# A change to a kernel

A Trainium2 kernel in raw Bass. Each change is traced through the code before it is run; then its result is given, and at the end why.

## The inputs

The reference program's inputs, by name, type and shape:

~~~text
L0_attn_x: float32 [4, 256, 256]
L0_attn_norm1_w: float32 [256]
L0_attn_left_W: float32 [256, 256]
L0_attn_left_b: float32 [256]
L0_attn_right_W: float32 [256, 256]
L0_attn_right_b: float32 [256]
L0_attn_conv_w: float32 [4, 256]
L0_attn_conv_b: float32 [256]
L0_attn_ga_W: float32 [256, 256]
L0_attn_ga_b: float32 [256]
L0_attn_gx_W: float32 [256, 256]
L0_attn_gx_b: float32 [256]
L0_attn_a_param: float32 [256]
L0_attn_out_W: float32 [256, 256]
L0_attn_out_b: float32 [256]
L0_attn_norm2_w: float32 [256]
L0_attn_up1_W: float32 [256, 768]
L0_attn_up1_b: float32 [768]
L0_attn_up2_W: float32 [256, 768]
L0_attn_up2_b: float32 [768]
L0_attn_down_W: float32 [768, 256]
L0_attn_down_b: float32 [256]
L0_ffn_gate_w: float32 [256, 8]
L0_ffn_w1: float32 [8, 256, 1024]
L0_ffn_b1: float32 [8, 1024]
L0_ffn_w2: float32 [8, 1024, 256]
L0_ffn_b2: float32 [8, 256]
L0_c: float32 [4, 256]
L0_wmod: float32 [256, 1536]
~~~

## The kernel

This version passes the check below. Parts that the changes do not touch are left out, as marked.

~~~python
from contextlib import ExitStack
import concourse.bass as bass
from concourse import mybir
ALU = mybir.AluOpType
ACT = mybir.ActivationFunctionType
F32 = mybir.dt.float32
F32R = mybir.dt.float32r
I32 = mybir.dt.int32
BF16 = mybir.dt.bfloat16
P = 128
HT = 512
CAP = 320
class Order:
    def __init__(self):
        self.filled, self.drained, self.at, self.next = [0] * 8, [0] * 8, {}, 0
    def take(self, key, drains=1, bank=None):
        b = self.next if bank is None else bank
        self.next = (b + 1) % 8
        self.filled[b] += 1
        self.at[key] = (b, self.filled[b], self.drained[b])
        self.drained[b] += drains
    def loop(self, key, bank):
        self.at[key] = (bank, self.filled[bank], self.drained[bank])
class Steps:
    def __init__(self, engine, sem):
        self.engine, self.sem, self.n = engine, sem, 0
    def mark(self, ins):
        ins.then_inc(self.sem, 1)
        self.n += 1
        return self.n
    def need(self, n):
        self.engine.wait_ge(self.sem, n)
    def link(self, ins):
        self.need(self.mark(ins))
def adaln_block(nc, I, out):
    B, S, D = I["L0_attn_x"].shape
    H = I["L0_attn_left_W"].shape[1]
    F = I["L0_attn_up1_W"].shape[1]
    _, E = I["L0_ffn_gate_w"].shape
    FE = I["L0_ffn_w1"].shape[2]
    T = B * S
    NH = T // HT
    TT = T // P
    TH = HT // P
    BH = HT // S
    KD, KH, KF, KE = D // P, H // P, F // P, FE // P
    TAPS = I["L0_attn_conv_w"].shape[0]
    PAD = TAPS - 1
# ... lines 49 to 57 left out
    order = Order()
    for key in ["cT", "mod_a", ("xh", 0, 0), ("xh", 0, 1), ("ms", 0), "vec", ("rb", 0), ("xh", 1, 0), ("xh", 1, 1)]:
        order.take(key, drains=2 if key[0] in ("xh", "rb") else 1)
    def take_side(side, hf):
        for m in range(KH):
            order.take((side, hf, m), drains=2 if side == "right" else 1)
# ... lines 64 to 66 left out
    order.take(("rb", 1), drains=2)
# ... lines 68 to 71 left out
    def take_out(hf):
        for dt in range(KD):
            order.take(("out", hf, dt))
# ... lines 75 to 77 left out
    for key in ["mod_b", "gb", "b1"]:
        order.take(key)
    take_gates(1)
# ... lines 81 to 86 stand in the diff
    def take_down(hf):
        for dt in range(KD):
            order.take(("down", hf, dt))
    def take_x2t(hf):
        for p in range(2):
            order.take(("x2t", hf, p), drains=2)
    def take_xh2(hf):
        for dt in range(KD):
            order.take(("xh2", hf, dt), drains=2)
# ... lines 96 to 98 left out
    def take_h2t(hf):
        for p in range(2):
            order.take(("h2t", hf, p))
# ... lines 102 to 107 left out
    order.take(("ms2", 1))
    take_up(0, 3)
    order.take(("rb2", 1), drains=2)
    take_up(0, 4)
    for dt in range(KD):
        order.take(("xr", 1, dt))
    take_up(0, 5)
    take_up(1, 0)
    take_down(0)
# ... lines 117 to 139 stand in the diff
    for j in range(4):
        order.loop(("s1", j), j)
        order.loop(("rest", j), 4 + j)
    ctx = ExitStack()
    with ctx:
        sem = lambda n: ctx.enter_context(nc.semaphore(n))
        bank = [ctx.enter_context(nc.psum_tensor(f"bank{b}", [P, HT], F32)) for b in range(8)]
        filled = [sem(f"bank_filled{b}") for b in range(8)]
        drained = [sem(f"bank_drained{b}") for b in range(8)]
        SA, CA, GA, SB, CB, GB = range(6)
        top = [(nc.sbuf_base + 31) // 32 * 32]
        def at(name, off, shape, dt=F32):
# ... lines 152 to 156 left out
        def new(name, shape, dt=F32):
            n = 4
            for s in shape:
                n *= s
            return at(name, region(n), shape, dt)
        ident = new("ident", [P])
# ... lines 163 to 167 left out
        mod = new("mod", [2 * 5, B])
# ... lines 169 to 172 left out
        gate_w = new("gate_w", [KD, E])
        b2_row = new("b2_row", [D])
        stat = new("stat", [TT, 6])
        mv = new("mv", [TT, 2])
        std = new("std", [TT])
        rstd = new("rstd", [TT])
        rms = new("rms", [2, TH])
        rinv = new("rinv", [2, TH])
        before = new("before", [E, E])
        earlier, all_ones = new("earlier", [P], BF16), new("all_ones", [P], BF16)
        sel_16 = new("sel_16", [TT, E], BF16)
        slot_base = new("slot_base", [E])
        overflow = new("overflow", [1], I32)
        slot_a, slot_b = new("slot_a", [TT], I32), new("slot_b", [TT], I32)
        EXTRA = E + 2
        DX = D + EXTRA
        blank = new("blank", [(CAP + P - 1) // P, EXTRA])
# ... lines 190 to 195 stand in the diff
        o_n = top[0]
        n_hi = new("n_hi", [KD, T], F32R)
        n_lo = new("n_lo", [KD, T], F32R)
# ... lines 199 to 202 left out
        raw_a = new("raw_a", [len(first), KD, D])
# ... lines 204 to 221 left out
        HB = HT * 4
# ... lines 223 to 239 left out
        xhat2 = at("xhat2", o_t + 10 * HB, [TH, D])
# ... lines 241 to 246 left out
        w1_hi, w1_lo, w2_hi, w2_lo = [], [], [], []
# ... lines 248 to 272 left out
        ones = small[:, 0:1]
# ... lines 274 to 276 left out
        def M(which, dt, b):
            return mod[:, 2 * which + dt, b:b + 1]
# ... lines 279 to 284 left out
        vec_in, c_in, ffn_in = sem("vec_in"), sem("c_in"), sem("ffn_in")
# ... lines 286 to 293 left out
        mv_done, std_done, xhat_done = sem("mv_done"), sem("std_done"), sem("xhat_done")
# ... lines 295 to 300 left out
        x2_done = sem("x2_done")
        h2_hi, h2_lo = sem("h2_hi"), sem("h2_lo")
        top_done, exp_done = sem("top_done"), sem("exp_done")
# ... lines 304 to 315 left out
        w1_hi_done, w1_lo_done, w2_hi_done, w2_lo_done = sem("w1_hi_done"), sem("w1_lo_done"), sem("w2_hi_done"), sem("w2_lo_done")
        raw1_in, raw2_in = sem("raw1_in"), sem("raw2_in")
        e1_hi_done, e1_lo_done = sem("e1_hi_done"), sem("e1_lo_done")
        e2_hi_done, e2_lo_done = sem("e2_hi_done"), sem("e2_lo_done")
        eg_hi_done, eg_lo_done = sem("eg_hi_done"), sem("eg_lo_done")
        stored = sem("stored")
# ... lines 322 to 327 stand in the diff
            return ((m[0], n[0]), (m[0], n[1]), (m[1], n[0]))
        x_rows = nc.dram_tensor("x_rows", (E * T, DX), F32, kind="Internal").ap()
        gb_table = nc.dram_tensor("gb_table", (B, D), F32, kind="Internal").ap()
# ... lines 331 to 341 left out
        def _(sp):
# ... lines 343 to 369 left out
            sp.dma_start(by_expert[:, 0:CAP, 0:D],
                         xr[0:CAP].rearrange("(e c) d -> e c d", e=1).to_broadcast([E, CAP, D])).then_inc(rows_filled, 16)
            sp.dma_start(out_rows[T:T + CAP], xr[0:CAP]).then_inc(spare_in, 16)
            sp.wait_ge(blank_done, 2)
            for k in range(ST):
                n = P if k < ST - 1 else LAST
                sp.dma_start(by_expert[:, k * P:k * P + n, D:DX].rearrange("e p d -> p e d"),
                             blank[0:n, k:k + 1, :].to_broadcast([n, E, EXTRA])).then_inc(blank_in, 16)
# ... lines 378 to 380 left out
            sp.dma_start(gb_table, c_row[0:B, :]).then_inc(table_in, 16)
            sp.wait_ge(table_in, 16)
            sp.dma_start(gbb[:].rearrange("p b d -> p (b d)"),
                         gb_table.rearrange("(o b) d -> o (b d)", o=1).to_broadcast([P, B * D])).then_inc(gbb_in, 16)
# ... lines 385 to 438 left out
        def _(pe):
            def begin(key):
                b, _, need = order.at[key]
                if need:
                    pe.wait_ge(drained[b], need)
                return b, bank[b]
            def end(ins, b):
                ins.then_inc(filled[b], 1)
            def until_drained(key, times=1):
                b, _, before_ = order.at[key]
                pe.wait_ge(drained[b], before_ + times)
# ... lines 450 to 492 left out
            pe.wait_ge(xhat_done, 1)
# ... lines 494 to 501 left out
            pe.wait_ge(xhat_done, 2)
# ... lines 503 to 516 left out
            def side(name, n, hf):
                until_drained(("rb", hf), 2)
# ... lines 519 to 521 left out
            def stay_busy(key, w, n):
                b, ps = begin(key)
                for k in range(n):
                    ins = nc.tensor.matmul(ps[:], w[:, 0:P], w[:, 0:HT], start=True, stop=True)
                end(ins, b)
# ... lines 527 to 553 left out
            b, ps = begin("gb")
            for k in range(KD):
                ins = nc.tensor.matmul(ps[0:B, 0:D], cT[:, k, :], wmod_gb[:, k, :], start=(k == 0), stop=(k == KD - 1))
            end(ins, b)
            pe.wait_ge(ffn_in, 16 * 3)
            transposes("b1", lambda j: rows_e[0:E * KE, :], 1, E * KE)
            gates(1)
            pe.wait_ge(a_in[4], 16)
# ... lines 562 to 567 stand in the diff
                pe.wait_ge(n_lo_done, KD * (hf + 1))
                product(("up1", hf, m), wm(0, KD)(m), split_of(n_hi, n_lo, hf), KD)
                product(("up2", hf, m), wm(1, KD)(m), split_of(n_hi, n_lo, hf), KD)
            def down(hf, dts=range(KD)):
                wm_ready(3)
                pe.wait_ge(v_hi_done, KF * (hf + 1))
                pe.wait_ge(v_lo_done, KF * (hf + 1))
                for dt in dts:
                    product(("down", hf, dt), wm(2, KF)(dt), split_of(v_hi, v_lo, hf), KF)
            def to_tokens(key, hf, src):
                for p in range(2):
                    b, ps = begin((key, hf, p))
                    for q in range(2):
                        for dt in range(KD):
# ... lines 582 to 603 stand in the diff
                sel = sel_16
                b, ps = begin(("places", hf))
                t0 = hf * TH
                nc.tensor.matmul(ps[:, 0:TH * E], earlier[:], sel[:, t0:t0 + TH, :].rearrange("p t e -> p (t e)"), start=True, stop=False)
                nc.tensor.matmul(ps[:, TH * E:(TH + 1) * E], all_ones[:], sel[:, t0 + TH - 1, :], start=False, stop=False)
                for t in range(t0 + TH - 1):
                    a = max(t + 1 - t0, 0)
                    n = TH + 1 - a
                    ins = nc.tensor.matmul(ps[:, a * E:(a + n) * E].rearrange("p (t e) -> p t e", e=E), all_ones[:],
# ... lines 613 to 619 stand in the diff
                end(ins, b)
            def second_biases(hf):
                until_drained(("cwT", hf))
                for p in range(2):
                    b, ps = begin(("b2", hf, p))
                    for q in range(2):
                        t = hf * TH + 2 * p + q
                        ins = nc.tensor.matmul(ps[:, q * D:(q + 1) * D], cwT[0:E, t * P:(t + 1) * P], b2_row[0:E, :], start=True, stop=True)
                    end(ins, b)
# ... lines 629 to 637 left out
            x_blocks("xr", 1, x_tok)
            up(0, 5)
            up(1, 0)
# ... lines 641 to 665 stand in the diff
            def all_experts():
                pe.wait_ge(h2_hi, NH * KD)
                pe.wait_ge(h2_lo, NH * KD)
# ... lines 669 to 699 left out
            def first_layer(e):
                s = e % 2
                pe.wait_ge(w1_hi_done, e + 1)
# ... lines 703 to 743 left out
        def _(act):
            def full(key):
                b, n, _ = order.at[key]
                act.wait_ge(filled[b], n)
                return b, bank[b]
            def until_drained(key, times=1):
                b, _, before_ = order.at[key]
                act.wait_ge(drained[b], before_ + times)
# ... lines 752 to 762 left out
            def ln_root(n):
                hf = (n - 1) % NH
                act.wait_ge(mv_done, n)
                nc.scalar.activation(std[:, hf * TH:(hf + 1) * TH], mv[:, hf * TH:(hf + 1) * TH, 1], ACT.Sqrt,
                                     bias=eps_ln).then_inc(std_done, 1)
# ... lines 768 to 782 left out
            act.dma_start(rows_e[0:E * KE, :], I["L0_ffn_b1"].rearrange("e (k p) -> (e k) p", p=P)).then_inc(ffn_in, 16)
            act.dma_start(gate_w[:], packed(I["L0_ffn_gate_w"])).then_inc(ffn_in, 16)
            act.dma_start(b2_row[0:E, :], I["L0_ffn_b2"]).then_inc(ffn_in, 16)
# ... lines 786 to 791 left out
            until_drained("vec")
            act.wait_ge(lru_done, 1)
            def right(hf, m):
                n = hf * KH + m
                b, ps = full(("right", hf, m))
                nc.scalar.activation(rbuf[:, n, :, PAD:], ps[:].rearrange("p (b s) -> p b s", b=BH), ACT.Identity,
                                     bias=C("right_b", m)).then_inc(drained[b], 1)
                nc.scalar.activation(u[:, m, hs[hf]], ps[:], ACT.Identity, bias=lru[:, 7, m:m + 1],
                                     scale=C("conv_w", PAD * KH + m)).then_inc(drained[b], 1)
            def left(hf):
                for m in range(KH):
                    b, ps = full(("left", hf, m))
                    nc.scalar.activation(gel[:, m, hs[hf]], ps[:], ACT.Gelu, bias=C("left_b", m)).then_inc(drained[b], 1)
            def gate_functions(hf, m):
                for g, bias in enumerate(("ga_b", "gx_b")):
                    b, ps = full(("gate", hf, m, g))
                    nc.scalar.activation(tmp[:, 4 * g + hf * KH + m, :], ps[:], ACT.Sigmoid, bias=C(bias, m)).then_inc(drained[b], 1)
            def decays(hf):
                for k in range(hf * KH, (hf + 1) * KH):
                    m = k % KH
                    until_drained(("gate", hf, m, 0))
                    nc.scalar.activation(tmp[:, 8 + k, :], tmp[:, k, :], ACT.Exp, scale=lru[:, 5, m:m + 1]).then_inc(lru_out, 1)
                    act.wait_ge(lru_out, 2 * k + 1)
                    nc.scalar.activation(tmp[:, k, :], tmp[:, k, :], ACT.Tanh, scale=lru[:, 6, m:m + 1]).then_inc(lru_out, 1)
# ... lines 816 to 819 left out
            def keep_x(hf):
                for dt in range(KD):
                    b, ps = full(("xr", hf, dt))
                    nc.scalar.activation(xT[:, dt, hs[hf]], ps[:], ACT.Copy).then_inc(drained[b], 1)
# ... lines 824 to 843 left out
            def v_hi_of(n):
                until_drained(("up2", n // KF, n % KF))
                nc.scalar.activation(v_hi[:, n % KF, hs[n // KF]], v_tile[n % 4], ACT.Copy).then_inc(v_hi_done, 1)
            def up_gelu(n):
                b, ps = full(("up1", n // KF, n % KF))
                if n >= 4:
                    until_drained(("up2", (n - 4) // KF, (n - 4) % KF))
                nc.scalar.activation(g_tile[n % 4], ps[:], ACT.Gelu, bias=C("up1_b", n % KF)).then_inc(drained[b], 1)
                if n >= 1:
                    v_hi_of(n - 1)
            def keep_x2(hf):
                for p in range(2):
                    until_drained(("x2t", hf, p))
                    b, ps = full(("x2t", hf, p))
                    nc.scalar.activation(x2_tok[:, hf * TH + 2 * p:hf * TH + 2 * p + 2, :], ps[:].rearrange("p (q d) -> p q d", q=2),
                                         ACT.Copy).then_inc(drained[b], 1)
            def keep_h2(hf):
# ... lines 861 to 869 stand in the diff
                nc.scalar.activation(cwT[0:E, hs[hf]], ps[0:E, :], ACT.Copy).then_inc(drained[b], 1)
            def keep_biases(hf):
                for p in range(2):
                    b, ps = full(("b2", hf, p))
                    nc.scalar.activation(biases[:, hf * TH + 2 * p:hf * TH + 2 * p + 2, :], ps[:].rearrange("p (q d) -> p q d", q=2),
                                         ACT.Copy).then_inc(drained[b], 1)
            def w1_hi_of(e):
                act.wait_ge(raw1_in, (e + 1) * 16)
                nc.scalar.activation(w1_hi[e % 2][:], e_raw1[:].rearrange("p (k n) -> p k n", k=KD), ACT.Copy).then_inc(w1_hi_done, 1)
# ... lines 879 to 881 left out
            for n in range(NH * KF):
# ... lines 883 to 893 left out
                if n == KF:
                    w1_hi_of(0)
                if n == KF + 3:
                    ln_root(3)
# ... lines 898 to 912 stand in the diff
            def all_experts():
                b, n, _ = order.at[("busy", 2)]
                act.wait_ge(filled[b], n)
                for hf in range(NH):
                    for dt in range(KD):
                        nc.scalar.activation(n_hi[:, dt, hs[hf]], hT[:, dt, hs[hf]], ACT.Copy).then_inc(h2_hi, 1)
                act.wait_ge(rest_done, TT // 2)
                with act.Fori(0, E) as e:
# ... lines 921 to 924 left out
                    for n in range(NH * KE):
# ... lines 926 to 929 left out
                        nc.scalar.activation(g_raw[:, n % 4, :], bank[b][:], ACT.Gelu,
                                             bias=b1_now[:, f:f + 1]).then_inc(drained[b], 1)
# ... lines 932 to 936 left out
            def x_hi(e):
                for dt in range(KD):
                    b, base, _ = order.at[("rest", dt)]
                    act.wait_ge(filled[b], e + base + 1)
                    nc.scalar.activation(xe_hi[e % 2][:, dt, :], bank[b][:, 0:CAP], ACT.Copy).then_inc(xe_hi_done, 1)
            def own_gelu(e, f):
# ... lines 943 to 947 left out
                nc.scalar.activation(own_raw[:, f % 4, :], bank[b][:, 0:CAP], ACT.Gelu, bias=b1c[:, g:g + 1]).then_inc(drained[b], 1)
# ... lines 949 to 970 left out
        def _(dve):
            st = Steps(dve, dve_step)
            def full(key):
                b, n, _ = order.at[key]
                dve.wait_ge(filled[b], n)
                return b, bank[b]
            def until_drained(key, times=1):
                b, _, before_ = order.at[key]
                dve.wait_ge(drained[b], before_ + times)
# ... lines 980 to 986 left out
            dve.sem_inc(g_free, 4)
# ... lines 988 to 1038 left out
            def modulate(key, hf, scale, shift):
                for dt in range(KD):
                    b, ps = full((key, hf, dt))
                    for q in range(BH):
                        bb = hf * BH + q
                        nc.vector.tensor_scalar(hT[:, dt, bb * S:(bb + 1) * S], ps[:, q * S:(q + 1) * S],
                                                M(scale, dt, bb), M(shift, dt, bb), ALU.mult, ALU.add).then_inc(drained[b], 1)
# ... lines 1046 to 1050 left out
            def rms_inverse(key, hf, n):
                until_drained(key)
                nc.vector.reciprocal(rinv[:, hf, :], rms[:, hf, :]).then_inc(rinv_done, 1)
            def rms_apply(key, hf, src, w):
                b, ps = full(key)
                for dt in range(KD):
                    until_drained((src[0], hf, dt), src[1])
                for dt in range(KD):
                    ins = nc.vector.scalar_tensor_tensor(out=xn[:, dt, hs[hf]], in0=hT[:, dt, hs[hf]], scalar=C(w, dt), in1=ps[:],
                                                         op0=ALU.mult, op1=ALU.mult)
                    ins.then_inc(drained[b], 1)
                until_drained(key, 2)
            def rms_lo(key, hf, n):
                b, _, _ = order.at[key]
                for dt in range(KD):
                    dve.wait_ge(n_hi_done, KD * (n - 1) + dt + 1)
                    ins = nc.vector.tensor_tensor(n_lo[:, dt, hs[hf]], xn[:, dt, hs[hf]], n_hi[:, dt, hs[hf]].bitcast(F32), ALU.subtract)
                    ins.then_inc(n_lo_done, 1)
            rms_inverse(("ms", 0), 0, 1)
            ln_apply(x_tiles(1), xhat, 2).then_inc(xhat_done, 1)
            until_drained("vec")
# ... lines 1072 to 1075 left out
            nc.vector.tensor_tensor(lru[:, 7, :], lru[:, 0, :], cols[:, row["conv_b"]:row["conv_b"] + KH], ALU.add).then_inc(lru_done, 1)
            def conv(n):
                hf, m = n // KH, n % KH
                until_drained(("right", hf, m), 2)
                for k in range(PAD):
                    ins = nc.vector.scalar_tensor_tensor(
# ... lines 1082 to 1092 left out
            def m_lo(n):
                dve.wait_ge(wm_hi_done, len(done_m) + 1)
                nc.vector.tensor_tensor(wm_lo[:, n], raw_m[:, n], wm_hi[:, n].bitcast(F32), ALU.subtract).then_inc(wm_lo_done, 1)
# ... lines 1096 to 1107 left out
            def inputs(hf):
                for k in range(hf * KH, (hf + 1) * KH):
                    until_drained(("gate", hf, k % KH, 1))
                    last = st.mark(nc.vector.tensor_tensor(u_of(k), u[:, k % KH, hs[k // KH]], tmp[:, 4 + k, :], ALU.mult))
                return last
            def recur(k):
# ... lines 1114 to 1121 left out
                until_drained(("left", k // KH, k % KH))
                nc.vector.tensor_tensor(y_all[:, k % KH, hs[k // KH]], gel[:, k % KH, hs[k // KH]], u_of(k), ALU.mult).then_inc(y_done, 1)
            def x1_of(hf):
                for dt in range(KD):
                    b, ps = full(("out", hf, dt))
                    nc.vector.scalar_tensor_tensor(out=hT[:, dt, hs[hf]], in0=ps[:], scalar=C("out_b", dt), in1=hT[:, dt, hs[hf]],
                                                   op0=ALU.add, op1=ALU.add).then_inc(drained[b], 1)
            ready = inputs(0)
            conv(2)
            conv(3)
# ... lines 1132 to 1138 stand in the diff
            nc.vector.tensor_copy(b1c[:], ps[:, 0:E * KE]).then_inc(drained[b], 1)
            st.need(ready)
            recur(0)
# ... lines 1142 to 1151 left out
            bounded(c_row[0:B, :], bound_tmp[0:B, 0, :], bound_tmp[0:B, 1, :])
            dve.sem_inc(gb_bounded, 1)
            def v_of(n):
                hf, m = n // KF, n % KF
                until_drained(("up1", hf, m))
                b, ps = full(("up2", hf, m))
                if n >= 4:
# ... lines 1159 to 1166 stand in the diff
                    until_drained(("down", hf, dt))
                    for q in range(BH):
                        bb = hf * BH + q
                        xs = xT[:, dt, bb * S:(bb + 1) * S]
                        ins = nc.vector.scalar_tensor_tensor(out=xs, in0=tmp[:, 2 + dt, q * S:(q + 1) * S], scalar=M(GA, dt, bb), in1=xs,
                                                             op0=ALU.mult, op1=ALU.add)
                        ins.then_inc(x2_done if q else x2_half, 1)
            def x2_tiles(hf):
                tiles = []
                for p in range(2):
                    b, ps = full(("x2t", hf, p))
                    tiles += [(hf * TH + 2 * p + q, ps[:, q * D:(q + 1) * D]) for q in range(2)]
                return tiles
            def second_norm(hf):
                tiles = x2_tiles(hf)
                ln_apply(tiles, xhat2, hf + 3, [order.at[("x2t", hf, p)][0] for p in range(2)], first=hf * TH)
# ... lines 1183 to 1202 stand in the diff
                beats = rank_tmp[:, 0:half].rearrange("p (t e o) -> p t e o", t=TH, e=E)
                ties = rank_tmp[:, half:2 * half].rearrange("p (t e o) -> p t e o", t=TH, e=E)
                st.mark(nc.vector.tensor_tensor(beats, other, mine, ALU.is_gt))
                st.link(nc.vector.tensor_tensor(ties, other, mine, ALU.is_equal))
                dve.wait_ge(ident_done, 3)
                st.link(nc.vector.tensor_tensor(ties, ties, before[:].rearrange("p (t e) o -> p t e o", t=1).to_broadcast([P, TH, E, E]), ALU.mult))
                st.link(nc.vector.tensor_tensor(beats, beats, ties, ALU.add))
                rank = rt[:, 2, ts, :]
                st.link(nc.vector.tensor_reduce(rank, beats, mybir.AxisListType.X, ALU.add))
# ... lines 1212 to 1218 stand in the diff
                nc.vector.tensor_tensor(rt[:, 5, ts, :], rt[:, 3, ts, :], across(big[:, ts]), ALU.mult).then_inc(top_done, 1)
            def slots(hf):
                ts = slice(hf * TH, (hf + 1) * TH)
                b, ps = full(("places", hf))
                if hf == NH - 1:
                    most = small[:, 32:33]
                    st.link(nc.vector.tensor_reduce(most, ps[:, TH * E:(TH + 1) * E], mybir.AxisListType.X, ALU.max))
                    nc.vector.tensor_scalar(overflow[:], most, float(CAP), None, ALU.is_gt).then_inc(overflow_done, 1)
                slot, sel = rt[:, 7, ts, :], rt[:, 6, ts, :]
                st.need(slot_base_ready)
                nc.vector.tensor_tensor(slot, ps[:, 0:TH * E].rearrange("p (t e) -> p t e", e=E),
                                        slot_base[:].rearrange("p (t e) -> p t e", t=1).to_broadcast([P, TH, E]), ALU.add).then_inc(drained[b], 1)
                until_drained(("places", hf))
                st.link(nc.vector.tensor_tensor(slot, slot, sel, ALU.mult))
                st.mark(nc.vector.tensor_reduce(high[:, ts], slot, mybir.AxisListType.X, ALU.max))
                st.link(nc.vector.tensor_reduce(both[:, ts], slot, mybir.AxisListType.X, ALU.add))
                nc.vector.scalar_tensor_tensor(out=slot_a[:, ts], in0=both[:, ts], scalar=-1.0, in1=high[:, ts], op0=ALU.add, op1=ALU.subtract).then_inc(slots_done, 1)
                nc.vector.tensor_scalar(slot_b[:, ts], high[:, ts], -1.0, None, ALU.add).then_inc(slots_done, 1)
            def w1_lo_of(e):
                dve.wait_ge(w1_hi_done, e + 1)
                nc.vector.tensor_tensor(w1_lo[e % 2][:], e_raw1[:].rearrange("p (k n) -> p k n", k=KD), w1_hi[e % 2][:].bitcast(F32),
                                        ALU.subtract).then_inc(w1_lo_done, 1)
            def w2_lo_of(e):
                dve.wait_ge(w2_hi_done, e + 1)
                nc.vector.tensor_tensor(w2_lo[e % 2][:], e_raw2[:].rearrange("p (k n) -> p k n", k=KE), w2_hi[e % 2][:].bitcast(F32),
# ... lines 1244 to 1249 stand in the diff
                    rms_inverse(("ms2", 1), 1, 4)
                if n == 3:
                    rms_apply(("rb2", 1), 1, ("out", 1), "norm2_w")
                    m_lo(2)
                if n == 4:
                    rms_lo(("rb2", 1), 1, 2)
            until_drained(("xr", 0, 0))
# ... lines 1257 to 1282 stand in the diff
                    until_drained(("b2", hf, k))
                    until_drained(("h2t", hf, k))
                    until_drained(("x2t", hf, 1), 2)
                    if p == 0:
                        dve.wait_ge(gbb_in, 16)
                    g = gbb[:, 2 * p * P // S:2 * p * P // S + 1, :].to_broadcast([P, 2, D])
                    bits = biases[:, 2 * p:2 * p + 2, :]
                    st.link(nc.vector.tensor_tensor(bits, bits, h2_rows[:, 2 * p:2 * p + 2, 0:D], ALU.add))
                    st.link(nc.vector.tensor_tensor(bits, bits, g, ALU.mult))
                    nc.vector.tensor_tensor(x2_tok[:, 2 * p:2 * p + 2, :], x2_tok[:, 2 * p:2 * p + 2, :], bits, ALU.add).then_inc(rest_done, 1)
# ... lines 1293 to 1295 left out
            with dve.If(ov == 0):
                def x_lo(e):
                    for dt in range(KD):
                        b, base, _ = order.at[("rest", dt)]
                        dve.wait_ge(xe_hi_done, e * KD + dt + 1)
                        nc.vector.tensor_tensor(xe_lo[e % 2][:, dt, :], bank[b][:, 0:CAP], xe_hi[e % 2][:, dt, :].bitcast(F32), ALU.subtract).then_inc(xe_lo_done, 1)
                def own_lo_of(e, f):
                    dve.wait_ge(own_hi_done, e * KE + f + 1)
                    nc.vector.tensor_tensor(own_lo[e % 2][:, f, :], own_raw[:, f % 4, :], own_hi[e % 2][:, f, :].bitcast(F32), ALU.subtract).then_inc(own_lo_done, 1)
                def keep_y(e, k):
# ... lines 1306 to 1313 left out
                    nc.vector.scalar_tensor_tensor(out=y_tok[e % 2][0:n, k, :], in0=bank[b][0:n, 0:D], scalar=meta[0:n, e, k, e:e + 1],
                                                   in1=gb_rows[e % 2][0:n, k, :], op0=ALU.mult, op1=ALU.mult).then_inc(drained[b], 1)
# ... lines 1316 to 1332 left out
            with dve.Else():
                st.n = at_branch
                nc.vector.memset(acc[:], 0.0).then_inc(acc_turn, 1)
                for hf in range(NH):
                    for dt in range(KD):
                        dve.wait_ge(h2_hi, hf * KD + dt + 1)
                        nc.vector.tensor_tensor(n_lo[:, dt, hs[hf]], hT[:, dt, hs[hf]], n_hi[:, dt, hs[hf]].bitcast(F32), ALU.subtract).then_inc(h2_lo, 1)
                with dve.Fori(0, E) as e:
                    for n in range(NH * KE):
                        hf, f = n // KE, n % KE
                        dve.wait_ge(eg_hi_done, e * NH * KE + n + 1)
                        nc.vector.tensor_tensor(g_lo[:, f, hs[hf]], g_raw[:, n % 4, :], g_hi[:, f, hs[hf]].bitcast(F32), ALU.subtract).then_inc(eg_lo_done, 1)
                        dve.wait_ge(eg_lo_done, e * NH * KE + n + 1)
                        dve.sem_inc(g_free, 1)
                    for t8 in range(TT):
# ... lines 1348 to 1350 left out
                        nc.vector.scalar_tensor_tensor(out=acc[:, t8, :], in0=bank[b][:, 0:D], scalar=rt[:, 5, t8, bass.ds(e, 1)],
                                                       in1=acc[:, t8, :], op0=ALU.mult, op1=ALU.add).then_inc(drained[b], 1)
                        dve.wait_ge(drained[b], e * (TT // 4) + before_ + t8 // 4 + 1)
                        dve.sem_inc(acc_turn, 1)
                for t in range(TT):
                    st.link(nc.vector.tensor_tensor(acc[:, t, :], acc[:, t, :], gbb[:, t * P // S, :], ALU.mult))
                    nc.vector.tensor_tensor(acc[:, t, :], acc[:, t, :], x2_tok[:, t, :], ALU.add).then_inc(acc_done, 1)
        @block.gpsimd
        def _(pool):
            hs = [slice(h * HT, (h + 1) * HT) for h in range(NH)]
            load_vectors(pool, names[1::2], vec2_in)
            nc.gpsimd.memset(ident[:], 0.0).then_inc(ident_done, 1)
# ... lines 1363 to 1377 left out
            def until_drained(key, times=1):
                b, _, before_ = order.at[key]
                pool.wait_ge(drained[b], before_ + times)
            def lo(dst, whole, hi, done):
                nc.gpsimd.tensor_tensor(dst, whole, hi.bitcast(F32), ALU.subtract).then_inc(done, 1)
# ... lines 1383 to 1385 left out
            nc.gpsimd.iota(marks[:, :, D + E + 1:DX], [[1, TT // (S // P)], [0, S // P]], base=0, channel_multiplier=0).then_inc(marks_done, 1)
            for n in range(NH * KF):
                hf, m = n // KF, n % KF
                pool.wait_ge(v_hi_done, n + 1)
                lo(v_lo[:, m, hs[hf]], v_tile[n % 4], v_hi[:, m, hs[hf]], v_lo_done)
            def scatter(t, slots_, done):
                nc.gpsimd.indirect_dma_start(x_rows, bass.IndirectOffsetOnAxis(ap=slots_[:, t:t + 1], axis=0), h2_rows[:, t, :], None).then_inc(done, 16)
# ... lines 1393 to 1399 stand in the diff
                pool.wait_ge(slots_done, 2 * hf + 2)
                for j in range(TH):
# ... lines 1402 to 1410 left out
            with pool.If(ov == 0):
# ... lines 1412 to 1422 left out
                def add_y(e):
                    if e >= 1:
                        pool.wait_ge(y_added[(e - 1) % 2], 16 * ST * ((e - 1) // 2 + 1))
                    for k, n in spans:
                        b, _, before_ = order.at[("rest", 2 + k % 2)]
                        pool.wait_ge(drained[b], before_ + e * (1 if k % 2 else 2) + k // 2 + 1)
                        nc.gpsimd.indirect_dma_start(out_rows, bass.IndirectOffsetOnAxis(ap=ids[0:n, e, k, E:E + 1], axis=0),
                                                     y_tok[e % 2][0:n, k, :], None, compute_op=ALU.add).then_inc(y_added[e % 2], 16)
# ... lines 1431 to 1460 left out
~~~

## The check

Each version is built for the chip and then run in the instruction-level simulator with its race detector on. The run must end, and the outputs must be finite and agree with the reference within bounds. A version can fail by a data race, a semaphore race, a deadlock, NaN or inf, wrong values, a read of memory that it has not written, or a refusal by the build. The simulator fills memory that was never written with NaN and refuses most reads of bytes that still belong to an earlier tile.

## Change 1, to the kernel above

~~~diff
--- before.py
+++ after.py
@@ -81,6 +81,7 @@
     take_out(0)
     order.take(("ms2", 0))
     order.take(("rb2", 0), drains=2)
+    order.take("gate_sums")
     def take_up(hf, m):
         order.take(("up1", hf, m))
         order.take(("up2", hf, m))
@@ -117,23 +118,25 @@
     take_up(1, 1)
     take_up(1, 2)
     take_x2t(0)
+    order.take(("logits", 0))
     take_up(1, 3)
     take_up(1, 4)
     take_up(1, 5)
     take_xh2(0)
     order.take(("down", 1, 0))
-    order.take(("logits", 0), drains=2)
     take_h2t(0)
+    order.take(("places", 0))
     order.take(("down", 1, 1))
-    order.take(("places", 0))
+    take_x2t(1)
+    order.take(("logits", 1))
     order.take(("cwT", 0))
-    take_x2t(1)
+    order.take(("busy", 1), drains=0, bank=3)
+    order.take(("xh2", 1, 0), drains=2, bank=3)
+    order.take(("xh2", 1, 1), drains=2)
+    order.take(("places", 1))
+    order.take(("h2t", 1, 0))
+    order.take(("h2t", 1, 1), bank=1)
     take_biases(0)
-    order.take(("busy", 1), drains=0)
-    take_xh2(1)
-    order.take(("logits", 1), drains=2)
-    take_h2t(1)
-    order.take(("places", 1))
     order.take(("cwT", 1))
     take_biases(1)
     order.take(("busy", 2), drains=0)
@@ -190,6 +193,9 @@
         lru = new("lru", [8, KH])
         a_col = new("a_col", [KH])
         rt = new("rt", [9, TT, E])
+        gate_by_batch, shift_by_batch = [rt[:, n].rearrange("p t e -> p (t e)").rearrange("p (k b e) -> p k b e", k=KD, b=B) for n in (4, 8)]
+        gate_sums = new("gate_sums", [2, B, E])
+        centred = new("centred", [TH])
         o_xT = top[0]
         xT = new("xT", [KD, T])
         hT = new("hT", [KD, T])
@@ -322,6 +328,7 @@
         dve_step, pool_step = sem("dve_step"), sem("pool_step")
         acc_done = sem("acc_done")
         g_free, acc_turn = sem("g_free"), sem("acc_turn")
+        gates_scaled, centred_done = sem("gates_scaled"), sem("centred_done")
         bias_done, gb_bounded, gbb_in = sem("bias_done"), sem("gb_bounded"), sem("gbb_in")
         abs_done, x2_half = sem("abs_done"), sem("x2_half")
         def three(m, n):
@@ -562,6 +569,13 @@
             out_products(0)
             mean_square2(0)
             spread2(0)
+            pe.wait_ge(gates_scaled, 2)
+            b, ps = begin("gate_sums")
+            for g, w in enumerate((gate_by_batch, shift_by_batch)):
+                for dt in range(KD):
+                    ins = nc.tensor.matmul(ps[:, g * B * E:(g + 1) * B * E], ones.to_broadcast([P, P]), w[:, dt].rearrange("p b e -> p (b e)"),
+                                           start=(g == 0 and dt == 0), stop=(g == 1 and dt == KD - 1))
+            end(ins, b)
             wm_ready(2)
             def up(hf, m):
                 pe.wait_ge(n_hi_done, KD * (hf + 1))
@@ -582,22 +596,30 @@
                             t = hf * TH + 2 * p + q
                             ins = nc.tensor.transpose(ps[:, q * D + dt * P:q * D + (dt + 1) * P], src[:, dt, t * P:(t + 1) * P], ident[:])
                     end(ins, b)
-            def x2_to_tokens(hf):
-                pe.wait_ge(x2_done, KD * (hf + 1))
-                to_tokens("x2t", hf, xT)
+            def x2_and_logits(hf, dt):
+                pe.wait_ge(x2_done, KD * hf + dt + 1)
+                for p in range(2):
+                    b, ps = begin(("x2t", hf, p)) if dt == 0 else (order.at[("x2t", hf, p)][0], bank[order.at[("x2t", hf, p)][0]])
+                    for q in range(2):
+                        t = hf * TH + 2 * p + q
+                        ins = nc.tensor.transpose(ps[:, q * D + dt * P:q * D + (dt + 1) * P], xT[:, dt, t * P:(t + 1) * P], ident[:])
+                    if dt == KD - 1:
+                        end(ins, b)
+                b, ps = begin(("logits", hf)) if dt == 0 else (order.at[("logits", hf)][0], bank[order.at[("logits", hf)][0]])
+                for j in range(TH):
+                    t = hf * TH + j
+                    ins = nc.tensor.matmul(ps[:, j * E:(j + 1) * E], xT[:, dt, t * P:(t + 1) * P], gate_by_batch[:, dt, t * P // S, :],
+                                           start=(dt == 0 and j == 0), stop=(dt == KD - 1 and j == TH - 1))
+                if dt == KD - 1:
+                    end(ins, b)
             def xhat2_blocks(hf):
                 pe.wait_ge(xhat_done, hf + 3)
                 for dt in range(KD):
                     transposes(("xh2", hf, dt), lambda j: xhat2[:, j, dt * P:(dt + 1) * P], TH, P)
-            def logits(hf):
-                b, ps = begin(("logits", hf))
+            def h2_to_tokens(hf):
                 for dt in range(KD):
                     until_drained(("xh2", hf, dt), 2)
-                    for j in range(TH):
-                        t = hf * TH + j
-                        ins = nc.tensor.matmul(ps[:, j * E:(j + 1) * E], hT[:, dt, t * P:(t + 1) * P], gate_w[:, dt, :],
-                                               start=(dt == 0 and j == 0), stop=(dt == KD - 1 and j == TH - 1))
-                end(ins, b)
+                to_tokens("h2t", hf, hT)
             def places(hf):
                 pe.wait_ge(consts2_done, 3)
                 pe.wait_ge(sel_done, hf + 1)
@@ -613,7 +635,7 @@
                                            sel[:, t:t + 1, :].to_broadcast([P, n, E]), start=False, stop=(t == t0 + TH - 2))
                 end(ins, b)
             def turn_weights(hf):
-                pe.wait_ge(top_done, 2 * hf + 2)
+                pe.wait_ge(top_done, 3 * hf + 3)
                 b, ps = begin(("cwT", hf))
                 for j in range(TH):
                     ins = nc.tensor.transpose(ps[0:E, j * P:(j + 1) * P], rt[:, 5, hf * TH + j, :], ident[:])
@@ -641,25 +663,25 @@
             down(0)
             up(1, 1)
             up(1, 2)
-            x2_to_tokens(0)
+            for dt in range(KD):
+                x2_and_logits(0, dt)
             up(1, 3)
             up(1, 4)
             up(1, 5)
             xhat2_blocks(0)
             down(1, [0])
-            logits(0)
-            to_tokens("h2t", 0, hT)
+            h2_to_tokens(0)
+            places(0)
             down(1, [1])
-            places(0)
+            x2_and_logits(1, 0)
             turn_weights(0)
-            x2_to_tokens(1)
-            second_biases(0)
+            x2_and_logits(1, 1)
             pe.wait_ge(w1_hi_done, 1)
             stay_busy(("busy", 1), w1_hi[0].rearrange("p k n -> p (k n)"), 6)
             xhat2_blocks(1)
-            logits(1)
-            to_tokens("h2t", 1, hT)
             places(1)
+            h2_to_tokens(1)
+            second_biases(0)
             turn_weights(1)
             second_biases(1)
             stay_busy(("busy", 2), w1_hi[0].rearrange("p k n -> p (k n)"), 16)
@@ -861,9 +883,27 @@
                 for p in range(2):
                     b, ps = full(("h2t", hf, p))
                     nc.scalar.activation(h2_rows[:, hf * TH + 2 * p:hf * TH + 2 * p + 2, 0:D], ps[:].rearrange("p (q d) -> p q d", q=2), ACT.Copy).then_inc(drained[b], 1)
+            def modulate2(hf):
+                for dt in range(KD):
+                    b, ps = full(("xh2", hf, dt))
+                    for q in range(BH):
+                        bb = hf * BH + q
+                        nc.scalar.activation(hT[:, dt, bb * S:(bb + 1) * S], ps[:, q * S:(q + 1) * S], ACT.Identity,
+                                             scale=M(CB, dt, bb), bias=M(SB, dt, bb)).then_inc(drained[b], 1)
+            def norm2(hf):
+                act.wait_ge(centred_done, 1)
+                for j in range(TH):
+                    b, ps = full(("x2t", hf, j // 2))
+                    ins = nc.scalar.activation(xhat2[:, j, :], ps[:, j % 2 * D:(j % 2 + 1) * D], ACT.Identity,
+                                               scale=rstd[:, hf * TH + j:hf * TH + j + 1], bias=centred[:, j:j + 1])
+                    if j % 2:
+                        ins.then_inc(drained[b], 1)
+                for p in range(2):
+                    until_drained(("x2t", hf, p))
+                act.sem_inc(xhat_done, 1)
             def numerators(hf):
                 ts = slice(hf * TH, (hf + 1) * TH)
-                until_drained(("logits", hf), 2)
+                act.wait_ge(top_done, 3 * hf + 1)
                 nc.scalar.activation(rt[:, 1, ts, :], rt[:, 0, ts, :], ACT.Exp).then_inc(exp_done, 1)
             def keep_weights(hf):
                 b, ps = full(("cwT", hf))
@@ -898,15 +938,18 @@
                 if n == KF + 4:
                     keep_x2(0)
             v_hi_of(NH * KF - 1)
-            numerators(0)
+            modulate2(0)
             keep_h2(0)
             w2_hi_of(0)
+            numerators(0)
+            ln_root(4)
             keep_weights(0)
-            ln_root(4)
+            norm2(1)
+            modulate2(1)
+            keep_h2(1)
             keep_biases(0)
             keep_x2(1)
             numerators(1)
-            keep_h2(1)
             keep_weights(1)
             keep_biases(1)
             w1_hi_of(1)
@@ -1132,7 +1175,12 @@
             b, ps = full("mod_b")
             nc.vector.tensor_copy(mod[:, 2 * GA:2 * GB, :], ps[:, 2 * GA * B:2 * GB * B].rearrange("p (j b) -> p j b", b=B)).then_inc(drained[b], 1)
             until_drained("mod_b")
-            st.mark(nc.vector.tensor_scalar(mod[:, 2 * CB:2 * CB + 2, :], mod[:, 2 * CB:2 * CB + 2, :], 1.0, None, ALU.add))
+            st.link(nc.vector.tensor_scalar(mod[:, 2 * CB:2 * CB + 2, :], mod[:, 2 * CB:2 * CB + 2, :], 1.0, None, ALU.add))
+            dve.wait_ge(ffn_in, 16 * 3)
+            gates_now = gate_w[:].rearrange("p k (o e) -> p k o e", o=1).to_broadcast([P, KD, B, E])
+            for w, which in ((gate_by_batch, CB), (shift_by_batch, SB)):
+                by_batch = mod[:, 2 * which:2 * which + 2, :].rearrange("p k (b o) -> p k b o", o=1).to_broadcast([P, KD, B, E])
+                nc.vector.tensor_tensor(w, gates_now, by_batch, ALU.mult).then_inc(gates_scaled, 1)
             b, ps = full("gb")
             nc.vector.tensor_copy(c_row[0:B, :], ps[0:B, 0:D]).then_inc(drained[b], 1)
             b, ps = full("b1")
@@ -1159,8 +1207,8 @@
                     dve.wait_ge(v_lo_done, n - 3)
                 nc.vector.scalar_tensor_tensor(out=v_tile[n % 4], in0=ps[:], scalar=C("up2_b", m), in1=g_tile[n % 4],
                                                op0=ALU.add, op1=ALU.mult).then_inc(drained[b], 1)
-            def x2_of(hf):
-                for dt in range(KD):
+            def x2_of(hf, dts=range(KD)):
+                for dt in dts:
                     b, ps = full(("down", hf, dt))
                     nc.vector.scalar_tensor_tensor(out=tmp[:, 2 + dt, :], in0=ps[:], scalar=C("down_b", dt), in1=hT[:, dt, hs[hf]],
                                                    op0=ALU.add, op1=ALU.add).then_inc(drained[b], 1)
@@ -1183,20 +1231,35 @@
                 until_drained(("x2t", hf, 0))
                 until_drained(("x2t", hf, 1))
                 dve.sem_inc(xhat_done, 1)
-            def centre(hf):
+            def token_logits(hf):
                 ts = slice(hf * TH, (hf + 1) * TH)
+                bs = slice(hf * BH, (hf + 1) * BH)
+                def per_token(v):
+                    return v.rearrange("p (b q e) -> p b q e", b=BH, e=1).to_broadcast([P, BH, TH // BH, E])
+                def per_batch(g):
+                    return gate_sums[:, g, bs, :].rearrange("p b (q e) -> p b q e", q=1).to_broadcast([P, BH, TH // BH, E])
+                lg = rt[:, 0, ts, :].rearrange("p (b q) e -> p b q e", b=BH)
                 b, ps = full(("logits", hf))
-                lg = ps[:, 0:TH * E].rearrange("p (t e) -> p t e", e=E)
-                nc.vector.tensor_reduce(big[:, ts], lg, mybir.AxisListType.X, ALU.max).then_inc(drained[b], 1)
+                dve.wait_ge(mv_done, hf + 3)
+                st.link(nc.vector.tensor_tensor(lg, per_token(mv[:, ts, 0]), per_batch(0), ALU.mult))
+                nc.vector.tensor_tensor(lg, ps[:, 0:TH * E].rearrange("p (b q e) -> p b q e", b=BH, e=E), lg, ALU.subtract).then_inc(drained[b], 1)
                 until_drained(("logits", hf))
-                nc.vector.tensor_tensor(rt[:, 0, ts, :], lg, across(big[:, ts]), ALU.subtract).then_inc(drained[b], 1)
+                if hf:
+                    inverse(hf)
+                    nc.vector.scalar_tensor_tensor(out=centred[:], in0=mv[:, ts, 0], scalar=-1.0, in1=rstd[:, ts],
+                                                   op0=ALU.mult, op1=ALU.mult).then_inc(centred_done, 1)
+                st.link(nc.vector.tensor_tensor(lg, lg, per_token(rstd[:, ts]), ALU.mult))
+                st.link(nc.vector.tensor_tensor(lg, lg, per_batch(1), ALU.add))
+            def inverse(hf):
+                ts = slice(hf * TH, (hf + 1) * TH)
+                dve.wait_ge(std_done, hf + 3)
+                st.link(nc.vector.reciprocal(rstd[:, ts], std[:, ts]))
             big, high, both = small[:, 24:24 + TT], small[:, 40:40 + TT], small[:, 48:48 + TT]
             def across(v):
                 return v.rearrange("p (t e) -> p t e", e=1).to_broadcast([P, TH, E])
             def choose(hf):
                 ts = slice(hf * TH, (hf + 1) * TH)
-                dve.wait_ge(exp_done, hf + 1)
-                pe_ = rt[:, 1, ts, :]
+                pe_ = rt[:, 0, ts, :]
                 mine = pe_.rearrange("p t (e o) -> p t e o", o=1).to_broadcast([P, TH, E, E])
                 other = pe_.rearrange("p t (o e) -> p t o e", o=1).to_broadcast([P, TH, E, E])
                 half = TH * E * E
@@ -1212,7 +1275,14 @@
                 sel = rt[:, 6, ts, :]
                 nc.vector.tensor_scalar(sel_16[:, ts, :], rank, 2.0, None, ALU.is_lt).then_inc(sel_done, 1)
                 st.link(nc.vector.tensor_scalar(sel, rank, 2.0, None, ALU.is_lt))
-                st.link(nc.vector.tensor_tensor(rt[:, 3, ts, :], sel, pe_, ALU.mult))
+            def centre(hf):
+                ts = slice(hf * TH, (hf + 1) * TH)
+                st.link(nc.vector.tensor_reduce(big[:, ts], rt[:, 0, ts, :], mybir.AxisListType.X, ALU.max))
+                nc.vector.tensor_tensor(rt[:, 0, ts, :], rt[:, 0, ts, :], across(big[:, ts]), ALU.subtract).then_inc(top_done, 1)
+            def weights(hf):
+                ts = slice(hf * TH, (hf + 1) * TH)
+                dve.wait_ge(exp_done, hf + 1)
+                st.link(nc.vector.tensor_tensor(rt[:, 3, ts, :], rt[:, 6, ts, :], rt[:, 1, ts, :], ALU.mult))
                 st.link(nc.vector.tensor_reduce(big[:, ts], rt[:, 3, ts, :], mybir.AxisListType.X, ALU.add))
                 st.link(nc.vector.reciprocal(big[:, ts], big[:, ts]))
                 nc.vector.tensor_tensor(h2_rows[:, ts, D:D + E], rt[:, 3, ts, :], across(big[:, ts]), ALU.mult).then_inc(top_done, 1)
@@ -1244,6 +1314,9 @@
                                         ALU.subtract).then_inc(w2_lo_done, 1)
             for n in range(KF + 1):
                 v_of(n)
+                if n == 0:
+                    b, ps = full("gate_sums")
+                    nc.vector.tensor_copy(gate_sums[:], ps[:, 0:2 * B * E].rearrange("p (g b e) -> p g b e", g=2, b=B)).then_inc(drained[b], 1)
                 if n == 1:
                     x1_of(1)
                 if n == 2:
@@ -1257,26 +1330,30 @@
             until_drained(("xr", 0, 1))
             x2_of(0)
             v_of(KF + 1)
+            until_drained("gate_sums")
             w1_lo_of(0)
             v_of(KF + 2)
             ln_stats(x2_tiles(0))
             v_of(KF + 3)
             second_norm(0)
+            token_logits(0)
             v_of(KF + 4)
             v_of(KF + 5)
-            modulate("xh2", 0, CB, SB)
+            until_drained(("up2", 1, KF - 1))
+            choose(0)
             centre(0)
-            choose(0)
-            slots(0)
             until_drained(("xr", 1, 0))
             until_drained(("xr", 1, 1))
-            x2_of(1)
+            x2_of(1, [0])
+            slots(0)
+            weights(0)
+            x2_of(1, [1])
             ln_stats(x2_tiles(1))
-            second_norm(1)
-            modulate("xh2", 1, CB, SB)
+            token_logits(1)
+            choose(1)
             centre(1)
-            choose(1)
             slots(1)
+            weights(1)
             for hf in range(NH):
                 for k in range(2):
                     p = 2 * hf + k
@@ -1393,7 +1470,7 @@
             def to_experts(hf):
                 for p in range(2):
                     until_drained(("h2t", hf, p))
-                pool.wait_ge(top_done, 2 * hf + 1)
+                pool.wait_ge(top_done, 3 * hf + 2)
                 pool.wait_ge(slots_done, 2 * hf + 1)
                 for j in range(TH):
                     scatter(hf * TH + j, slot_a, a_scattered[hf])
~~~

### Trace

1. The hunks, in order.
 - Order: `gate_sums` is added after `("rb2", 0)`. `logits` moves beside `x2t` with one drain. `places`, `busy 1`, `xh2` and `h2t` of half 1 are reordered, with banks 3 and 1 forced.
 - Memory: views of `rt` 4 and 8, plus `gate_sums` and `centred`. Semaphores: `gates_scaled`, `centred_done`.
 - PE: a `gate_sums` product, `x2_and_logits(hf, dt)`, `h2_to_tokens`, `top_done` at `3 * hf + 3`, and a new call order.
 - ACT: `modulate2`, `norm2`, and `numerators` on `top_done`; new call order.
 - DVE: scaled gates, `x2_of(hf, dts)`, `token_logits`, `inverse`, `choose`/`centre`/`weights`; new call order.
 - Pool: `top_done` at `3 * hf + 2`.

2. Sizes. `ps[:, q*D...]` with two q in 512 columns gives D = 256 and KD = 2. Four `conv` calls give KH = 2, and `take_up(0, 5)` gives KF = 6. `ones` is `small[:, 0:1]`. One `x2_done` per dt needs BH = 2, so B = 4, S = 256, TT = 8, TH = 4. `rt[:, n]` holds 8E values and the view needs KD*B*E = 8E: it fits. Printed lines use `rt` 0, 1, 2, 3, 5, 6, 7 only. Space grows by about 8E+4 words, which is small.

3. Algebra. The old logits were sum of (rstd(x-mu)c + s)w. The new ones are `ps - mu*sum(cw)`, times rstd, plus sum(sw), with c holding the added 1 because the mod add is now `st.link`. Token t uses batch `t * P // S`: t = 0,1 batch 0, t = 7 batch 3, and `per_batch` takes BH batches with TH//BH tokens each. It agrees. Ranking on logits instead of exp keeps the order; only fp32 rounding differs.

4. `gate_sums` product. Is its data written first? DVE waits `ffn_in` 48, writes both views, each with `gates_scaled` 1; PE waits 2. `start` is set only for g=0, dt=0. By the Trainium skill on PSUM, a later write where the bits are clear overwrites, so the g=1 columns start right. DVE copies it at n == 0, and `until_drained("gate_sums")` stands before `token_logits`. PE fills it before `up(0, 0)`, so no cycle.

5. Banks. The left-out take lines hide the absolute position, but the remaining groups (sides 8, `ms` 1, gates of half 0, `out` 1, `xr` 0, ups) fit the hidden line counts and total 63 takes before `("x2t", 0, 0)`, giving bank 7. Then: x2t0 7,0; logits0 1; ups 2 to 7; xh2_0 0,1; down(1,0) 2; h2t0 3,4; places0 5; down(1,1) 6; x2t1 7,0; logits1 1; cwT0 2; busy and xh2(1,0) 3; xh2(1,1) 4; places1 5; h2t(1,0) 6; h2t(1,1) 1; b2 of half 0 2,3; cwT1 4; b2 of half 1 5,6; busy2 7.

6. Can `("h2t", 1, 1)` in bank 1 stall? `keep_x2(1)` is behind `keep_h2(1)` on ACT, so a bank of x2t1 there would be a cycle. Under step 5, bank 1 was last logits1, drained once by DVE in `token_logits(1)`. Banks 7 and 0 are reused only by busy2 and later, after `keep_biases(0)` lets ACT reach `keep_x2(1)`. The forced banks fit exactly this.

7. Walk of half 1 for cycles. DVE: `choose(0)`, `centre(0)` (top_done 1), x2_of(1,[0]), `slots(0)`, `weights(0)`. PE: h2t0, places0 (sel_done 1), down(1,1), `x2_and_logits(1, 0)` at x2_done 3, turn_weights(0) at top_done 3. ACT: modulate2(0), keep_h2(0), w2_hi, numerators(0) at top_done 1, then `ln_root(4)` at mv_done 4. That needs x2t1 full, so x2_done 4, from DVE after weights(0), which needs only exp_done 1. PE's cwT0 start needs down(1,0) drained, not `keep_weights(0)`. No wait closes a ring. Then std_done 4 releases `inverse(1)`, centred_done 1 releases `norm2(1)`, xhat_done 4 releases xh2_1. ACT then needs h2t1, behind places1 (sel_done 2, DVE alone) and then b2 of half 0; numerators(1) needs top_done 4. `weights(1)` gets exp_done 2 after that, and turn_weights(1) gets top_done 6. It runs to the end.

8. Does an interleaved fill spoil a bank? x2t and logits lie in three banks. Transposes of dt=1 may clear bits but not data, and nothing accumulates there. In logits, dt=0, j=0 has `start`; j=1..3 overwrite clear columns, dt=1 adds. `end` comes only at dt = 1, so readers see both.

9. `xhat_done` has two incrementing engines. DVE's third comes before the `centred_done` instruction in DVE program order, and ACT's fourth follows a wait on that. The waits at 3 and 4 are each met by one fixed set. `top_done` is DVE alone: 1,2,3 then 4,5,6, and Pool's 2 and 5 follow the `h2_rows` weight write.

10. `xhat2`: ACT overwrites it for half 1 after `modulate2(0)` saw both xh2_0 banks filled, so PE's reads are done. `hT` half 1 is written after x2_of(1) through x2_done, x2t, and xh2. ACT's reads of `mod` CB and SB come after DVE's link through the same chain. Rstd is linked before `centred`. In `norm2`, j=1 and j=3 carry the drain; ACT is strict FIFO by the Trainium skill on PSUM, and the later waits cover both banks.

11. Is `rank_tmp` safe, now that `choose(0)` runs before xh2_0 is drained and `choose(1)` beside `norm2(1)`? Its allocation is left out. Any overlap with `xhat2` cannot be read here. The added `until_drained(("up2", 1, KF - 1))` finishes the last DVE read of `g_tile` and write of `v_tile` first. Nothing printed shows an overlap.

12. `big` in `weights`: its write follows exp_done, which follows centre's completed read through top_done. `rt` 0 is centred after choose's links. In `token_logits`, each in-place reuse is linked or follows `until_drained`. Operands: PSUM appears once per vector instruction, ACT scale and bias are [P, 1] fp32, and all the broadcast views have matching shapes.

13. Weighing. The riskiest new access is h2t(1,1) in bank 1, closed by logits1's single drain in `token_logits`. Hidden overlap of `rank_tmp` and hidden waits on `top_done` remain. No printed line gives a fault, so the forecast is a pass.

Verdict before the run: it passes the check (chance of passing: 77 in 100).

### Result

The version passed the check.

## Why change 1 passed

A near version failed with a data race:

~~~text
RaceCondition: Single-core race (core 0)
READ(mv_63) without proper synchronization with prior op WRITE(mv_63) which is DVE instruction #216, but this READ is only synchronized with DVE instructions through #215.
Prior Instruction I-3739 : DVE BNStatsAggregate wait:S[dve_step]>=91 out=[dt.float32@mv_63_set+8:[[16, 128], [1, 2]]] in=[dt.float32@stat_62_set+24:[[48, 128], [1, 6]]] 
Current Instruction I-3744 : DVE TensorTensor wait:S[bank_filled1]>=11 out=[dt.float32@rt_79_set+32:[[576, 128], [1, 32]]] in=[dt.float32@mv_63_set+8:[[16, 128], [2, 4], [0, 8]], dt.float32@gate_sums_80_set+16:[[64, 128], [8, 2], [0, 2], [1, 8]]] op=AluOpType.mult  update:S[dve_step]++1
~~~

From that version to this one:

~~~diff
--- before.py
+++ after.py
@@ -131,8 +131,11 @@
     order.take(("logits", 1))
     order.take(("cwT", 0))
+    order.take(("busy", 1), drains=0, bank=3)
+    order.take(("xh2", 1, 0), drains=2, bank=3)
+    order.take(("xh2", 1, 1), drains=2)
+    order.take(("places", 1))
+    order.take(("h2t", 1, 0))
+    order.take(("h2t", 1, 1), bank=1)
     take_biases(0)
-    take_xh2(1)
-    order.take(("places", 1))
-    take_h2t(1)
     order.take(("cwT", 1))
     take_biases(1)
@@ -674,8 +677,10 @@
             turn_weights(0)
             x2_and_logits(1, 1)
-            second_biases(0)
+            pe.wait_ge(w1_hi_done, 1)
+            stay_busy(("busy", 1), w1_hi[0].rearrange("p k n -> p (k n)"), 6)
             xhat2_blocks(1)
             places(1)
             h2_to_tokens(1)
+            second_biases(0)
             turn_weights(1)
             second_biases(1)
@@ -1236,4 +1241,5 @@
                 lg = rt[:, 0, ts, :].rearrange("p (b q) e -> p b q e", b=BH)
                 b, ps = full(("logits", hf))
+                dve.wait_ge(mv_done, hf + 3)
                 st.link(nc.vector.tensor_tensor(lg, per_token(mv[:, ts, 0]), per_batch(0), ALU.mult))
                 nc.vector.tensor_tensor(lg, ps[:, 0:TH * E].rearrange("p (b q e) -> p b q e", b=BH, e=E), lg, ALU.subtract).then_inc(drained[b], 1)
~~~

The place most easily broken is the first read in `token_logits`: `st.link(nc.vector.tensor_tensor(lg, per_token(mv[:, ts, 0]), per_batch(0), ALU.mult))`. It takes the means in `mv`, which earlier instructions of the same engine wrote. The Trainium skill's Vector page says that program order there does not make a read-after-write safe. `dve.wait_ge(mv_done, hf + 3)` orders the pair.

The near version lacks that line. Its message names I-3739, a `BNStatsAggregate` writing `mv_63`, and I-3744, a `TensorTensor` reading it with only `wait:S[bank_filled1]>=11`, synchronized through #215 while the write is #216. The output shape `[1, 32]` and `gate_sums_80_set+16` fit that multiply for half 1: batch 2 times 8 experts is 16. Waiting for the logits bank says nothing about the engine's own aggregate.

For half 0, `second_norm(0)` runs before `token_logits(0)`; it calls `ln_apply`, whose body is left out, so its protection of `mv` is likely, not printed. Half 1 calls `ln_stats` and then `token_logits(1)` directly.

The near version also differs in bank order, the `busy` product and the place of `second_biases(0)`; the message concerns none of these.

On a chip. No chip run of this version is shown, and a pass in the simulator leaves that open.

The trace in hindsight. The forecast was right, but no step tested the deciding pair, `mv` written in `ln_stats(x2_tiles(1))` and read in `token_logits(1)`. Step 7 uses `mv_done` only for `ln_root(4)`; step 12 speaks of "each in-place reuse" and passes over the first operand. The message supplies the rule's application.

Step 5 rests on left-out takes, as "fit the hidden line counts" admits; its bank 1 for `logits` of half 1 agrees with `bank_filled1` in the message. Step 11 rests on the hidden `rank_tmp` allocation, and step 2 inferred its shapes; the message's 8 experts and 2 batches per half agree. The pass settles the doubts over `rank_tmp` and the hidden `top_done` waits for the simulator only. Step 13 names bank 1 as the riskiest access; the run points to `mv`.

To carry over. When a change reads a Vector result in a new Vector instruction, look for a wait or an explicit drain that covers the producer, such as a wait on its own semaphore; a wait for a PSUM bank filled by another engine does not cover it unless that engine had waited for the result before filling the bank.
